# A change to a kernel

A Trainium2 kernel in raw Bass. Each change is traced through the code before it is run; then its result is given, and at the end why.

## The kernel

This version passes the check below. Parts that the changes do not touch are left out, as marked.

~~~python
import math
from contextlib import ExitStack
import numpy as np
import concourse.bass as bass
from concourse import mybir
F32 = mybir.dt.float32
F16 = mybir.dt.float16
F32R = mybir.dt.float32r
ALU = mybir.AluOpType
ACT = mybir.ActivationFunctionType
P = 128
BANK = 512
EPS = 1e-5
GB = 8
SKIPS = (2, 3, 4)
W_SCALE = 2.0 ** 6
A_SCALE = 2.0 ** 4
H_SCALE = 2.0 ** 14
GATES_FIRST = ("i", "g", "o")
GATES_NEXT = ("i", "g", "f", "o")
GATE_AT = {"i": 0, "f": 1, "g": 2, "o": 3}
LSTM_JOBS = [("lstm", 1, c) for c in range(2)] + [("lstm", p, k) for p in SKIPS for k in range(p)]
def gates_of(job):
    return GATES_FIRST if job[1] == 1 or job[2] == 0 else GATES_NEXT
def columns_of(job):
    return BANK if job[1] == 1 else GB * (P // job[1])
def matmul_us(columns, passes):
    return passes * (columns / 2.4 + 2.5) / 1e3
ROUNDED_US = 0.235
MIX_US = 2 * matmul_us(2 * P + 7, 1)
WIDE_US = 2 * matmul_us(2 * BANK, 1)
def vector_us(columns, rate=1):
    return (77 + columns / rate) / 960 - 0.01
def scalar_us(columns, pointers):
    return (51 + 93 * pointers + columns / 1.2) / 1e3
FRONT_PAIRED = 3
BACK_WIDE = 2
LAST_APART = True
def front_stage(paired=False):
    ops, bank_free = [], None
    for stage, parts, before in (("mix0", 4, None), ("lin0", 1, "mix0"), ("lin1", 4, "lin0"), ("mix1", 4, "lin1")):
# ... lines 42 to 57 left out
BANK_OF = {"i": 0, "g": 1, "f": 2, "o": 0}
def bank_of(job, gate):
    return 2 if gate == "o" and gates_of(job) == GATES_FIRST else BANK_OF[gate]
def bank_reader(job, gate):
    return [n for n in gates_of(job) if bank_of(job, n) == BANK_OF[gate]][-1]
# ... lines 63 to 121 left out
        after = ("back", "mixed_low", min(n, 1)) if wide else ("back", "z_stats", n - 1) if n else ("back", "mixed_low", 1)
# ... lines 123 to 141 left out
def count_signals():
    total, at = {}, {}
    for _, op, _, _ in front_stage() + lstm_stage() + back_stage():
        name = signal_of(op)
        if name:
            total[name] = total.get(name, 0) + 1
            at[op] = total[name]
    return total, at
EARLIER = {
# ... lines 151 to 160 left out
SIGNAL_US = {"PE": {"ACT": 0.21, "DVE": 0.2, "PE": 4.0}, "ACT": {"PE": 0.29, "DVE": 0.16},
             "DVE": {"PE": 0.18, "DVE": 0.13, "ACT": 0.13, "POOL": 0.16}, "POOL": {"DVE": 0.2}}
AHEAD = {("DVE", "odd"): 0.1, ("DVE", "even"): 0.1, ("DVE", "front"): 0.3, ("DVE", "back"): -0.15,
         ("ACT", "back"): 0.4}
AHEAD_KIND = {("ACT", "mix0", "out"): 0.75, ("ACT", "lin0", "out"): -0.05, ("ACT", "lstm", 3): 0.05,
              ("ACT", "back", "z_stored"): -0.15, ("DVE", "back", "residual"): 0.1, ("DVE", "back", "stats"): 0.05}
AHEAD_LAST = {("back", 3): 0.15, ("front", 1): 0.1, ("back", 1): -0.2, ("front", 0): -0.05, ("odd", 0): -0.05}
AHEAD_OP = {
# ... lines 169 to 280 left out
def ahead(engine, stream, op, from_last):
    kind = op[0][0:2] if isinstance(op[0], tuple) else op[0:2]
    return (AHEAD_OP.get((engine, stream, op), 0) + AHEAD.get((engine, stream), 0) + AHEAD_KIND.get((engine, *kind), 0)
            + AHEAD_LAST.get((stream, from_last), 0))
# ... lines 285 to 293 left out
    at = dict.fromkeys(queue, 0)
# ... lines 295 to 319 left out
def cut_order(halves):
    order = plan_order(halves)
    cuts = [t for t, q, op in order["PE"] if op == ("mix0", "product", 0, 0) and q % 2 == 0]
    chunks = {e: [[(q - 2 * k, op) for t, q, op in ops
                   if (k == 0 or t >= cuts[k]) and (k + 1 == len(cuts) or t < cuts[k + 1])]
                  for k in range(len(cuts))] for e, ops in order.items()}
    runs = [(k0, k1) for k0 in range(1, len(cuts)) for k1 in range(k0 + 1, len(cuts))
            if all(c[k] == c[k0] for c in chunks.values() for k in range(k0, k1))
            and all(q + 2 * k0 >= by for c in chunks.values() for q, op in c[k0] for by, _ in EARLIER.get(op, ()))]
    return chunks, max(runs, key=lambda r: r[1] - r[0])
def gnn_lstm_kernel(nc, x, adj, adjT, w0, b0_rep, w1, b1_rep, wih1, b_ih, b_hh, wr, gw1, gw2, vec1, vec2, out):
    HALVES = x.shape[0]
    GROUPS = HALVES // 2
    HW = GB * P
    CHUNKS = HALVES * 2
    PER, AT = count_signals()
    CHUNK_OF, (LOOP_FROM, LOOP_TO) = cut_order(HALVES)
    x1_dram = nc.dram_tensor("x1_kept", [HALVES, P, HW], F32, kind="Internal").ap()
    with ExitStack() as ctx:
        def sb(name, shape, dt=F32):
            return ctx.enter_context(nc.sbuf_tensor(name, shape, dt))
        def sem(name):
            return ctx.enter_context(nc.semaphore(name))
# ... lines 343 to 362 left out
        small = sb("small", [P, 16])
        neg_half = sb("neg_half", [P, GB])
        z = sb("z", [P, CHUNKS, 2, BANK])
        z_moments = sb("z_moments", [P, 2, CHUNKS, 6])
        x_front = sb("x_front", [P, 2, BANK])
        mixed = sb("mixed", [P, 2, BANK])
        h0T_at = nc.sbuf_base
        h0T = sb("h0T", [P, 2, BANK])
        h1_lo = nc.alloc_sbuf_tensor_at("h1_lo", [P, 2, BANK], F32R, offset=h0T_at)
        h1_hi = sb("h1_hi", [P, 2, BANK], F32R)
        def two(name, shape, dt=F32):
            return [sb(f"{name}{h}", shape, dt) for h in range(2)]
        h_hi = two("h_hi", [P, P, GB], F16)
        h_lo = two("h_lo", [P, P, GB], F16)
        s_hi = two("s_hi", [P, BANK], F16)
        s_lo = two("s_lo", [P, BANK], F16)
        acts = {n: two(f"gate_{n}", [P, BANK]) for n in "igfo"}
        cell = two("cell", [P, BANK])
        rows_sb = sb("rows_sb", [P, 2, BANK])
        normed_sb = sb("normed_sb", [P, 2, BANK])
        rows = rows_sb
        normed = normed_sb
        scale_diag, shift_diag, ones = (h0T[:, 0, n * P:(n + 1) * P] for n in range(3))
        shapes = (("bn", (GB, 6)), ("comb", (3, GB)), ("veps", (GB,)), ("rstd", (GB,)), ("mean_rstd", (GB,)))
        terms = {name: [sb(name, [P, *shape])[:]] for name, shape in shapes}
        for u in range(1, 4):
            at = 96 * (u - 1)
            for name, shape in shapes:
                size = math.prod(shape)
                t = acts["i"][0][:, at:at + size]
                terms[name].append(t.rearrange("p (a n) -> p a n", a=shape[0]) if len(shape) > 1 else t)
                at += size
        bn, comb, veps, rstd, mean_rstd = (terms[name] for name, _ in shapes)
        mv = sb("mv", [P, 2, 2])
        w_stage = z[:, 0:len(SKIPS), :, :]
        gw1_stage = z[:, len(SKIPS), 0, 0:2 * P].rearrange("p (j n) -> p j n", j=2)
        wih1_stage = z[:, len(SKIPS), 1, 0:3 * P].rearrange("p (j n) -> p j n", j=3)
        gate_bank = [[ctx.enter_context(nc.psum_tensor(f"gate_bank{h}{n}", [P, BANK], F32)) for n in range(3)]
                     for h in range(2)]
        front_bank = ctx.enter_context(nc.psum_tensor("front_bank", [P, BANK], F32))
        back_bank = ctx.enter_context(nc.psum_tensor("back_bank", [P, BANK], F32))
        setup_bank = gate_bank[1][2]
        row_bank = [gate_bank[0][0:2], gate_bank[1][0:2], [gate_bank[0][2], gate_bank[1][2]],
                    [front_bank, back_bank]]
        sem_adjT = sem("adjT_loaded")
# ... lines 408 to 425 left out
        S = {name: [sem(f"{name}{h}") for h in range(2)] if name in lstm_signals else sem(name) for name in PER}
# ... lines 427 to 436 left out
        last_z_stored = sem("last_z_stored")
        early_moments = sem("early_z_moments")
        sem_bn1 = sem("bn1_step")
        sem_bn1_pow = sem("bn1_pow")
        bn1_mean = sem("bn1_mean")
        r_ready = sem("r_ready")
        r_split = sem("r_split")
        r_high = sem("r_high")
        w2_ready = sem("w2_ready")
        z2_full = [sem(f"z2_full{m}") for m in range(4)]
        z2_kept = [sem(f"z2_kept{m}") for m in range(4)]
        z2_early = sem("early_z2_moments")
        sem_bn2 = sem("bn2_step")
        sem_bn2_pow = sem("bn2_pow")
        z2_terms = sem("z2_terms_ready")
        x1_back = sem("x1_back")
        x1_back_end = sem("x1_back_end")
        bn2_mean = sem("bn2_mean")
        y_full = [sem(f"y_full{u}") for u in range(4)]
        y_mom = [sem(f"y_moments{u}") for u in range(4)]
        y_rstd = [sem(f"y_rstd{u}") for u in range(4)]
        y_norm = [sem(f"y_normed{u}") for u in range(4)]
        y_last = sem("y_last_normed")
        y_here = sem("y_normed_by_vector")
        y_out = sem("y_stored")
        y_shift = [sem(f"y_shift{u}") for u in range(4)]
        def signal(ins, op, h):
            name = signal_of(op)
            ins.then_inc(S[name][h] if name in lstm_signals else S[name], 1)
        def wait(eng, op, g, h):
            name = signal_of(op)
            if name in lstm_signals:
                eng.wait_ge(S[name][h], g * PER[name] + AT[op])
            else:
                eng.wait_ge(S[name], g * (2 * PER[name]) + (h * PER[name] + AT[op]))
        def wait_earlier(eng, op, g, h, by):
            h_then = (h - by) % 2
            g_then = g + (h - by) // 2 if (h - by) // 2 else g
            if not (isinstance(g_then, int) and g_then < 0):
                wait(eng, op, g_then, h_then)
        def loads(g, h, extra=0):
            return g * 32 + (16 * h + 16 + extra)
        def run(eng, engine, emit):
            def chunk(k, at):
                for q, op in CHUNK_OF[engine][at]:
                    emit(op, k + q // 2 if q // 2 else k, q % 2)
            for k in range(LOOP_FROM):
                chunk(k, k)
            with eng.Fori(LOOP_FROM, LOOP_TO) as k:
                chunk(k, LOOP_FROM)
            for k in range(LOOP_TO, len(CHUNK_OF[engine])):
                chunk(k, k)
        def paired(g, h):
            return isinstance(g, int) and 2 * g + h < FRONT_PAIRED
        def wide(g, h):
            return isinstance(g, int) and 2 * g + h >= HALVES - BACK_WIDE
        def agg(n):
            both = rows[:, n, :].bitcast(F16)
            return both[:, 0:BANK], both[:, BANK:2 * BANK]
        def front_to(g, h, n):
            return back_bank if paired(g, h) and n == 1 else front_bank
        def back_to(g, h, n):
            return gate_bank[0][n - 1] if wide(g, h) and n else back_bank
# ... lines 500 to 502 left out
        TURN = 8
        FIRST_SPLIT, SPLIT = (7,), (2, 6, 7)
        FIRST_RELUS, RELU_ORDER = (0, 1, 2, 3, 4, 7, 5, 6), (2, 0, 1, 6, 3, 4, 7, 5)
        def split_parts(c, k, j):
            return 2 * k + j + 1 if isinstance(c, int) and c == 0 else (
                c * (2 * len(SPLIT)) + (2 * k + j + 1 - 2 * (len(SPLIT) - len(FIRST_SPLIT))))
        def turn_order(c):
            return (FIRST_SPLIT, FIRST_RELUS) if isinstance(c, int) and c == 0 else (SPLIT, RELU_ORDER)
# ... lines 511 to 514 left out
        LAST = HALVES // 4 - 1
        free_at_start = [z2_kept, y_norm]
        FIRST_LOADS, LOADS = 4, 8
        STAY_WARM = 20
        WARM_UP = 8
        block = ctx.enter_context(nc.Block())
        def flat(t):
            return t.rearrange("p a n -> p (a n)")
        def last_z_bank(n):
            return last_bank[(0, 2, 1, 3)[n]]
        def half_of(dram, g, h):
            if isinstance(g, int):
                return dram[2 * g + h]
            return dram[bass.ds(2 * g + h, 1)].rearrange("o p n -> p (o n)")
        def x1_at(g, h):
            return z[:, bass.ds(4 * g + 2 * h, 2), 1, :]
        @block.sync
        def _(sp):
            sp.dma_start(x_front[:, 0, :], x[0][:, 0:BANK]).then_inc(sem_x_first, 16)
            sp.dma_start(x_front[:, 1, :], x[0][:, BANK:2 * BANK]).then_inc(sem_x, 16)
            for dst, src in ((adj_sb[:], adj), (w0_sb[:], w0), (bias0[:], b0_rep),
                             (w1_sb[:], w1)):
                sp.dma_start(dst, src).then_inc(sem_first, 16)
            for dst, src in ((bias1[:], b1_rep), (lstm_bias[:], b_ih), (bhh_sb[:], b_hh), (wih1_stage, wih1),
                             (gw1_stage, gw1), (gw2_sb[:], gw2), (v1_sb[:], vec1), (v2_sb[:], vec2)):
                sp.dma_start(dst, src).then_inc(sem_loaded, 16)
            sp.dma_start(w_stage, wr).then_inc(sem_wr, 16)
            sp.dma_start(flat(rows[:]), x[0]).then_inc(sem_xb, 16)
            def next_front(g, h):
                wait(sp, ("mix0", "product", 1, 3), g, h)
                g_next, h_next = (g, 1) if h == 0 else (g + 1, 0)
                sp.dma_start(flat(x_front[:]), half_of(x, g_next, h_next)).then_inc(sem_x, 16)
            def back(g, h, more=True):
                wait(sp, ("back", "normed", 1), g, h)
                sp.dma_start(half_of(x1_dram, g, h), flat(normed[:])).then_inc(sem_kept, 16)
                if more:
                    wait(sp, ("back", "z", 3), g, h)
                    g_next, h_next = (g, 1) if h == 0 else (g + 1, 0)
                    sp.dma_start(flat(rows[:]), half_of(x, g_next, h_next)).then_inc(sem_xb, 16)
            for q in range(4):
                next_front(q // 2, q % 2)
# ... lines 556 to 562 left out
            back(GROUPS - 3, 1)
            for q in range(HALVES - 4, HALVES - 1):
                back(q // 2, q % 2, q + 2 < HALVES)
            sp.wait_ge(last_normed, 2)
            sp.dma_start(x1_dram[HALVES - 1], flat(normed[:])).then_inc(sem_kept, 16)
            sp.wait_ge(sem_kept, 16 * HALVES)
            def fetch_x1(g, h, signal):
                for c in range(2):
                    sp.wait_ge(z2_full[2 * h + c], g + 1)
                sp.dma_start(x1_at(g, h), half_of(x1_dram, g, h).rearrange("p (a n) -> p a n", a=2)
                             ).then_inc(signal, 16)
            with sp.Fori(0, GROUPS - 1) as g:
                for h in range(2):
                    fetch_x1(g, h, x1_back)
            for h in range(2):
                fetch_x1(GROUPS - 1, h, x1_back_end)
            def store(t, u):
                g, h = 2 * t + u // 2, u % 2
                sp.wait_ge(y_norm[u], t + 2)
                sp.dma_start(half_of(out, g, h).rearrange("p (a n) -> p a n", a=2), x1_at(g, h)).then_inc(y_out, 16)
            with sp.Fori(0, LAST) as t:
                for u in range(4):
                    store(t, u)
            for u in range(2):
                store(LAST, u)
            sp.wait_ge(y_here, 1)
            store(LAST, 2)
            for n in range(2):
                if n == 0:
                    sp.wait_ge(y_last, 1)
                else:
                    sp.wait_ge(y_here, 2)
                sp.dma_start(out[HALVES - 1][:, n * BANK:(n + 1) * BANK], z[:, CHUNKS - 2 + n, 1, :]
                             ).then_inc(y_out, 16)
            sp.wait_ge(y_out, 16 * (HALVES + 1))
        @block.gpsimd
        def _(pool):
            for pair in free_at_start:
                for s in pair:
                    pool.sem_inc(s, 1)
            nc.gpsimd.memset(ident[:], 0.0).then_inc(sem_ident, 1)
            nc.gpsimd.memset(neg_half[:], -0.5).then_inc(sem_ident, 1)
            pool.wait_ge(sem_ident, 2)
            nc.gpsimd.affine_select(out=ident[:], in_=ident[:], compare_op=ALU.not_equal, fill=1.0, base=0,
                                    pattern=[[-1, P]], channel_multiplier=1).then_inc(sem_ident, 1)
            pool.wait_ge(sem_degree, 4)
            nc.gpsimd.tensor_tensor(small[:, 3:4], small[:, 2:3], neg_half[:, 0:1], ALU.pow).then_inc(sem_setup_pool, 1)
            def emit(op, g, h):
                wait(pool, ("back", "moments", 2), g, h)
                signal(nc.gpsimd.tensor_tensor(rstd[0][:], veps[0][:], neg_half[:], ALU.pow), op, h)
            run(pool, "POOL", emit)
            for n in range(2):
                at = slice(4 * n, 4 * n + 4)
                pool.wait_ge(last_moments, 4 * n + 4)
                nc.gpsimd.tensor_tensor(rstd[0][:, at], veps[0][:, at], neg_half[:, at], ALU.pow).then_inc(last_rstd, 1)
            pool.wait_ge(sem_bn1, 2)
            nc.gpsimd.tensor_tensor(small[:, 6:8], small[:, 4:6], neg_half[:, 0:2], ALU.pow).then_inc(sem_bn1_pow, 1)
            for c in range(CHUNKS // TURN):
                split, relus = turn_order(c)
                for k, m in enumerate(split):
                    parts = r_parts[SPLIT.index(m)]
                    pool.wait_ge(r_ready, c * (2 * TURN) + (2 * relus.index(m) + 2))
                    if c > 1 or (c and m in FIRST_SPLIT):
                        pool.wait_ge(z2_full[m % 4], (c - 1) * (TURN // 4) + (m // 4 + 1))
                    for j in range(2):
                        nc.gpsimd.tensor_copy(parts[:, j, 0:BANK], z[:, c * TURN + m, j, :]).then_inc(r_high, 1)
                    for j in range(2):
                        pool.wait_ge(r_high, split_parts(c, k, j))
                        nc.gpsimd.tensor_tensor(parts[:, j, BANK:2 * BANK], z[:, c * TURN + m, j, :],
                                                parts[:, j, 0:BANK], ALU.subtract).then_inc(r_split, 1)
            pool.wait_ge(sem_bn2, 2)
            nc.gpsimd.tensor_tensor(small[:, 13:14], small[:, 12:13], neg_half[:, 0:1], ALU.pow).then_inc(sem_bn2_pow, 1)
            def row_powers(t, u, at=slice(0, GB), seen=0):
                first_twice = 1 if u == 0 and not seen and not (isinstance(t, int) and t == 0) else 0
                done = t + 1 + first_twice + seen
                pool.wait_ge(y_mom[u], 4 * done)
                nc.gpsimd.tensor_tensor(rstd[u][:, at], veps[u][:, at], neg_half[:, at], ALU.pow).then_inc(y_rstd[u], 1)
                pool.wait_ge(y_rstd[u], done)
                nc.gpsimd.tensor_tensor(mean_rstd[u][:, at], comb[u][:, 2, at], rstd[u][:, at], ALU.mult
                                        ).then_inc(y_shift[u], 1)
            row_powers(0, 0, slice(0, 4))
            row_powers(0, 0, slice(4, 8), 1)
            for u in range(1, 4):
                row_powers(0, u)
            for t in range(1, LAST + 1):
                for u in range(4):
                    row_powers(t, u)
        def window(t, p, k):
            nw = P // p
            return t[:, k:k + p * (nw - 1) + 1:p, :]
        def by_node(t):
            return t.rearrange("p (w b) -> p w b", b=GB)
        @block.tensor
        def _(pe):
            mm = nc.tensor.matmul
            def keep_warm(bank, count):
                for _ in range(count):
                    mm(bank[:], s_hi[0][:, 0:P], s_hi[0][:], start=True, stop=True)
# ... lines 661 to 778 left out
                def high_part(dst, w, v, start):
                    mm(dst, w[0], v[0], start=start, stop=False)
                    mm(dst, w[1], v[0], start=False, stop=False)
# ... lines 782 to 830 left out
            def z2_turn(c):
                split, relus = turn_order(c)
                for m in range(TURN):
                    to = z2_bank[m % 4][:]
                    pe.wait_ge(z2_kept[m % 4], c * (TURN // 4) + (m // 4 + 1))
                    if m in split:
                        parts = r_parts[SPLIT.index(m)]
                        pe.wait_ge(r_split, split_parts(c, split.index(m), 1))
                        for j in range(2):
                            high, low = parts[:, j, 0:BANK], parts[:, j, BANK:2 * BANK]
                            mm(to, w2_hi[:, j, :], high, start=(j == 0), stop=False)
                            mm(to, w2_lo[:, j, :], high, start=False, stop=False)
                            last = mm(to, w2_hi[:, j, :], low, start=False, stop=(j == 1))
                    else:
                        for j in range(2):
                            pe.wait_ge(r_ready, c * (2 * TURN) + (2 * relus.index(m) + j + 1))
                            last = mm(to, gw2_sb[:, j, :],
                                      z[:, bass.ds(c * TURN + m, 1), j, :].rearrange("p o n -> p (o n)"),
                                      start=(j == 0), stop=(j == 1))
                    last.then_inc(z2_full[m % 4], 1)
            z2_turn(0)
            with pe.Fori(1, CHUNKS // TURN) as c:
                z2_turn(c)
            def x1_rows(t, u, n, first):
                return mm(row_bank[u][n][:], ident[:],
                          z[:, bass.ds(8 * t + (2 * u + n), 1), 1, :].rearrange("p o n -> p (o n)"),
                          start=first, stop=not first, skip_group_check=True)
            def shift_in(to, stop=False):
                for b in range(4):
                    last = mm(to[:, b * P:(b + 1) * P], ones, shift_diag, start=False, stop=stop and b == 3,
                              skip_group_check=True)
                return last
            def z2_rows(t, u, n, b, stop):
                at = slice(b * P, (b + 1) * P)
                return mm(row_bank[u][n][:, at],
                          z[:, 8 * t + 2 * u + n, 0, at], scale_diag,
                          start=False, stop=stop, skip_group_check=True)
            def rows_out(t, u, x1_there=()):
                pe.wait_ge(y_norm[u], t + 1)
                for n in range(2):
                    if n not in x1_there:
                        x1_rows(t, u, n, True)
                    shift_in(row_bank[u][n])
                    for b in range(4):
                        last = z2_rows(t, u, n, b, b == 3)
                    last.then_inc(y_full[u], 1)
            pe.wait_ge(x1_back, 16 * (HALVES - 2))
            for u in range(2):
                pe.wait_ge(z2_kept[u], CHUNKS // 4 + 1)
            for u, n in ((0, 0), (0, 1), (1, 0)):
                x1_rows(0, u, n, True)
            for m in range(2, 4):
                pe.wait_ge(z2_kept[m], CHUNKS // 4 + 1)
            pe.wait_ge(z2_terms, 2)
            for b in range(4):
                z2_rows(0, 0, 0, b, False)
            pe.wait_ge(z2_terms, 3)
            for n in range(2):
                if n:
                    for b in range(4):
                        z2_rows(0, 0, n, b, False)
                shift_in(row_bank[0][n], True).then_inc(y_full[0], 1)
            rows_out(0, 1, (0,))
            for u in range(2, 4):
                rows_out(0, u)
            pe.wait_ge(x1_back_end, 32)
            for t in range(1, HALVES // 4):
                for u in range(4):
                    rows_out(t, u)
        @block.scalar
        def _(act):
            activation = nc.scalar.activation
            act.dma_start(adjT_sb[:], adjT).then_inc(sem_adjT, 16)
            act.wait_ge(sem_zeros, 1)
            activation(small[:, 0:1], s_hi[0][:, 0:1], ACT.Sigmoid)
            def weights_high(s):
                activation(w_hi[:, s], w_stage[:, s], ACT.Copy, scale=W_SCALE).then_inc(sem_high, 1)
            def first_weights():
                act.wait_ge(sem_wr, 16)
                weights_high(0)
            def other_weights():
                weights_high(1)
                weights_high(2)
                activation(gw1_hi[:], gw1_stage, ACT.Copy, scale=W_SCALE).then_inc(sem_high, 1)
            first_pair = {(0, ("mix1", "out", 1)): first_weights, (1, ("lin0", "out", 1)): other_weights}
            def emit(op, g, h):
                emit_one(op, g, h)
                if isinstance(g, int) and g == 0 and (h, op) in first_pair:
                    first_pair[h, op]()
            def emit_one(op, g, h):
                if isinstance(op[0], tuple):
                    job, what = op[0:2]
                    n = columns_of(job)
# ... lines 924 to 965 left out
            for n in range(2):
                act.wait_ge(last_mix, n + 1)
                activation(agg(n)[0], last_mix_bank[n][:], ACT.Copy).then_inc(last_mixed, 1)
            for n in range(4):
                act.wait_ge(last_z_stats, n + 1)
# ... lines 971 to 975 left out
            def relus(c):
                for m in turn_order(c)[1]:
                    for j in range(2):
                        at = z[:, bass.ds(c * TURN + m, 1), j, :].rearrange("p o n -> p (o n)")
                        activation(at, at, ACT.Relu, bias=small[:, 10 + j:11 + j], scale=small[:, 8 + j:9 + j]
                                   ).then_inc(r_ready, 1)
            relus(0)
            with act.Fori(1, CHUNKS // TURN) as c:
                relus(c)
            def normed_rows(t, u, first=0, count=GB):
                for k in range(first, first + count):
                    n, b = k // 4, k % 4
                    at = z[:, bass.ds(8 * t + (2 * u + n), 1), 1, b * P:(b + 1) * P]
                    ins = activation(at.rearrange("p o n -> p (o n)"), row_bank[u][n][:, b * P:(b + 1) * P],
                                     ACT.Identity, bias=mean_rstd[u][:, k:k + 1], scale=rstd[u][:, k:k + 1])
                return ins
            for n in range(2):
                act.wait_ge(y_shift[0], n + 1)
                ins = normed_rows(0, 0, 4 * n, 4)
            ins.then_inc(y_norm[0], 1)
            for u in range(1, 4):
                act.wait_ge(y_shift[u], 1)
                normed_rows(0, u).then_inc(y_norm[u], 1)
            with act.Fori(1, LAST) as t:
                for u in range(4):
                    act.wait_ge(y_shift[u], t + 1 + (u == 0))
                    normed_rows(t, u).then_inc(y_norm[u], 1)
            for u in range(4):
                act.wait_ge(y_shift[u], LAST + 1 + (u == 0))
                normed_rows(LAST, u, 0, GB if u < 2 else 4).then_inc(y_last if u == 3 else y_norm[u], 1)
        @block.vector
        def _(dve):
            ve = nc.vector
            ve.memset(s_hi[0][:], 0.0).then_inc(sem_zeros, 1)
            dve.wait_ge(sem_adjT, 16)
            dve.wait_ge(sem_first, 16 * FIRST_LOADS)
            dve.wait_ge(sem_ident, 3)
            scratch = normed_sb
            ve.tensor_copy(ident16[:], ident[:])
            ve.tensor_tensor(scratch[:, 0, 0:P], adj_sb[:], ident[:], ALU.mult)
            ve.tensor_tensor(scratch[:, 0, P:2 * P], adj_sb[:], adjT_sb[:], ALU.add)
            ve.tensor_tensor(adj_sb[:], adj_sb[:], ident[:], ALU.add).then_inc(sem_degree, 1)
            dve.wait_ge(sem_degree, 1)
            ve.tensor_tensor(scratch[:, 1, 0:P], scratch[:, 0, P:2 * P], scratch[:, 0, 0:P], ALU.subtract
                             ).then_inc(sem_degree, 1)
            dve.wait_ge(sem_degree, 2)
            ve.reduce_sum(small[:, 1:2], scratch[:, 1, 0:P], mybir.AxisListType.X).then_inc(sem_degree, 1)
            dve.wait_ge(sem_degree, 3)
            ve.tensor_scalar_add(small[:, 2:3], small[:, 1:2], 1.0).then_inc(sem_degree, 1)
# ... lines 1025 to 1027 left out
            def over4(t):
                return t[:].unsqueeze(1).broadcast_to([P, 4, P])
            def split_input_weights():
                dve.wait_ge(sem_loaded, 16 * LOADS)
                ve.tensor_copy(wih1_hi[:], wih1_stage).then_inc(sem_wih, 1)
                dve.wait_ge(sem_wih, 1)
                ve.tensor_tensor(wih1_lo[:], wih1_stage, wih1_hi[:].bitcast(F32), ALU.subtract).then_inc(sem_wih, 1)
                ve.tensor_tensor(lstm_bias[:], lstm_bias[:], bhh_sb[:], ALU.add).then_inc(sem_setup, 1)
                dve.wait_ge(sem_setup_pool, 1)
                ve.tensor_scalar(normed_sb[:, 1, P:2 * P], ident[:], small[:, 3:4], None, ALU.mult).then_inc(sem_setup, 1)
            def split_weights(s):
                if s == 0:
                    dve.wait_ge(sem_wr, 16)
                dve.wait_ge(sem_high, s + 1)
                for m in range(2):
                    last = ve.scalar_tensor_tensor(out=w_lo[:, s, m, :], in0=w_stage[:, s, m, :], scalar=W_SCALE,
                                                   in1=w_hi[:, s, m, :], op0=ALU.mult, op1=ALU.subtract)
                last.then_inc(sem_split, 1)
            def prepare_back():
                dve.wait_ge(sem_high, 4)
                ve.scalar_tensor_tensor(out=gw1_lo[:], in0=gw1_stage, scalar=W_SCALE, in1=gw1_hi[:], op0=ALU.mult,
                                        op1=ALU.subtract).then_inc(sem_split, 1)
            def scale_ahat():
                dve.wait_ge(sem_setup_pe, 2)
                ve.tensor_scalar(ahatT[:], setup_bank[:, 0:P], small[:, 3:4], A_SCALE, ALU.mult, ALU.mult).then_inc(sem_ahat, 1)
# ... lines 1053 to 1083 left out
            def row_stats(t, bn_t, n):
                for b in range(4):
                    last = ve.bn_stats(bn_t[:, 4 * n + b, :], t[:, b * P:(b + 1) * P])
                return last
# ... lines 1088 to 1100 left out
            def normalize(src, dst, comb_t, rstd_t, n):
                for b in range(4 * n, 4 * n + 4):
                    at = slice(b * P, (b + 1) * P)
                    last = ve.tensor_scalar(flat(dst[:])[:, at], flat(src[:])[:, at], comb_t[:, 2, b:b + 1],
                                            rstd_t[:, b:b + 1], ALU.subtract, ALU.mult)
                return last
            def back_rows(op, g, h):
# ... lines 1108 to 1120 left out
                elif what == "normed":
                    if n == 0:
                        wait(dve, ("back", "rstd"), g, h)
                        if isinstance(g, int):
                            if 2 * g + h > 0:
# ... lines 1126 to 1175 left out
            def early_aggregate(j):
                ve.bn_aggr(mv[:, j, :], z_moments[:, j, 0:CHUNKS - 2, :].rearrange("p c s -> p (c s)")
                           ).then_inc(early_moments, 1)
            wait(dve, ("back", "z_stats", 3), GROUPS - 1, 0)
            dve.wait_ge(sem_x, 16 * HALVES)
            for n in range(2):
                at = slice(4 * n, 4 * n + 4)
                dve.wait_ge(last_tokens, n + 1)
                ve.scalar_tensor_tensor(out=rows[:, n, :], in0=last_mix_bank[n][:], scalar=1.0 / H_SCALE,
                                        in1=x_front[:, n, :], op0=ALU.mult, op1=ALU.add).then_inc(last_residual, 1)
                dve.wait_ge(last_residual, n + 1)
                row_stats(rows[:, n, :], bn[0], n).then_inc(last_moments, 1)
                for step in range(3):
                    dve.wait_ge(last_moments, 4 * n + step + 1)
                    row_moments(bn[0][:, at, :], comb[0][:, :, at], veps[0][:, at], step).then_inc(last_moments, 1)
            dve.wait_ge(sem_kept, 16 * (HALVES - 1))
            for n in range(2):
                dve.wait_ge(last_rstd, n + 1)
                normalize(rows, normed, comb[0], rstd[0], n).then_inc(last_normed, 1)
            for n in range(2):
                early_aggregate(n)
                dve.wait_ge(last_mixed, n + 1)
                high, low = agg(n)
                ve.tensor_tensor(low, last_mix_bank[n][:], high, ALU.subtract).then_inc(last_low, 1)
            dve.wait_ge(early_moments, 2)
            ve.memset(z_moments[:, :, CHUNKS - 3, 3:4], BANK * (CHUNKS - 2.0))
# ... lines 1202 to 1209 left out
            for j in range(2):
                last = ve.bn_aggr(mv[:, j, :], z_moments[:, j, :, :].rearrange("p c s -> p (c s)")[:, 6 * (CHUNKS - 2) - 3:])
            last.then_inc(sem_bn1, 1)
            dve.wait_ge(sem_bn1, 1)
            scale = 1.0 / (W_SCALE * A_SCALE)
            ve.tensor_scalar(small[:, 4:6], mv[:, 0:2, 1], scale ** 2, EPS, ALU.mult, ALU.add).then_inc(sem_bn1, 1)
            ve.scalar_tensor_tensor(out=small[:, 14:16], in0=mv[:, 0:2, 0], scalar=-scale, in1=v1_sb[:, 0, :],
                                    op0=ALU.mult, op1=ALU.subtract).then_inc(bn1_mean, 1)
            dve.wait_ge(bn1_mean, 1)
            ve.tensor_tensor(small[:, 12:14], small[:, 14:16], v1_sb[:, 1, :], ALU.mult).then_inc(bn1_mean, 1)
            dve.wait_ge(bn1_mean, 2)
            dve.wait_ge(sem_bn1_pow, 1)
            ve.tensor_tensor(small[:, 8:10], small[:, 6:8], v1_sb[:, 1, :], ALU.mult)
            for j in range(2):
                last = ve.scalar_tensor_tensor(out=small[:, 10 + j:11 + j], in0=small[:, 12 + j:13 + j],
                                               scalar=small[:, 6 + j:7 + j], in1=v1_sb[:, 2, j:j + 1],
                                               op0=ALU.mult, op1=ALU.add)
            last.then_inc(sem_bn1, 1)
            ve.memset(ones, 1.0).then_inc(z2_terms, 1)
            ve.tensor_scalar(gw2_sb[:], gw2_sb[:], W_SCALE, None, ALU.mult).then_inc(w2_ready, 1)
            dve.wait_ge(w2_ready, 1)
            ve.tensor_copy(w2_hi, gw2_sb[:]).then_inc(w2_ready, 1)
            dve.wait_ge(w2_ready, 2)
            ve.tensor_tensor(w2_lo, gw2_sb[:], w2_hi, ALU.subtract).then_inc(w2_ready, 1)
            def z2_stats(c, m):
                dve.wait_ge(z2_full[m], c + 1)
                return ve.bn_stats(z_moments[:, 0, bass.ds(4 * c + m, 1), :].rearrange("p o s -> p (o s)"), z2_bank[m][:])
            def keep_z2(c, m):
                ve.tensor_scalar(z[:, bass.ds(4 * c + m, 1), 0, :].rearrange("p o n -> p (o n)"),
                                 z2_bank[m][:], 1.0 / W_SCALE, v2_sb[:, 0:1], ALU.mult, ALU.add).then_inc(z2_kept[m], 1)
            def z2_triples(c):
                return z_moments[:, 0, :, :].rearrange("p c s -> p (c s)")[:, max(6 * c - 3, 0):]
            def early_z2(c0, c1, turn):
                dve.wait_ge(z2_early, 3 * turn + 1)
                ve.bn_aggr(mv[:, 0, :], z2_triples(c0)[:, 0:6 * (c1 - c0) + (3 if c0 else 0)]).then_inc(z2_early, 1)
                dve.wait_ge(z2_early, 3 * turn + 2)
                ve.memset(z_moments[:, 0, c1 - 1, 3:4], float(BANK * c1))
                ve.tensor_copy(z_moments[:, 0, c1 - 1, 4:5], mv[:, 0, 0:1])
                ve.tensor_scalar(z_moments[:, 0, c1 - 1, 5:6], mv[:, 0, 1:2], float(BANK * c1), None, ALU.mult
                                 ).then_inc(z2_early, 1)
            QUARTERS = CHUNKS // 4
            with dve.Fori(0, QUARTERS // 2) as c:
                for m in range(4):
                    z2_stats(c, m)
# ... lines 1254 to 1276 left out
            ve.scalar_tensor_tensor(out=small[:, 14:15], in0=mv[:, 0, 0:1], scalar=-1.0 / W_SCALE, in1=v2_sb[:, 0:1],
                                    op0=ALU.mult, op1=ALU.subtract).then_inc(bn2_mean, 1)
            dve.wait_ge(bn2_mean, 1)
            ve.tensor_tensor(small[:, 15:16], small[:, 14:15], v2_sb[:, 1:2], ALU.mult).then_inc(bn2_mean, 1)
# ... lines 1281 to 1284 left out
            ve.scalar_tensor_tensor(out=small[:, 2:3], in0=small[:, 15:16], scalar=small[:, 13:14], in1=v2_sb[:, 2:3],
                                    op0=ALU.mult, op1=ALU.add).then_inc(sem_bn2, 1)
            def row_steps(bn_t, comb_t, veps_t, step):
                mean_e, m2_e, mean_o, m2_o = (bn_t[:, :, n] for n in (1, 2, 4, 5))
                apart, m2, minus_mean = (comb_t[:, n, :] for n in range(3))
                if step == 0:
                    ve.scalar_tensor_tensor(out=m2, in0=m2_e, scalar=P * EPS, in1=m2_o, op0=ALU.add, op1=ALU.add)
                    return ve.tensor_tensor(apart, mean_e, mean_o, ALU.subtract)
                if step == 1:
                    ve.scalar_tensor_tensor(out=minus_mean, in0=apart, scalar=-0.5, in1=mean_o, op0=ALU.mult,
                                            op1=ALU.subtract)
                    return ve.scalar_tensor_tensor(out=veps_t, in0=apart, scalar=0.25, in1=apart, op0=ALU.mult,
                                                   op1=ALU.mult)
                return ve.scalar_tensor_tensor(out=veps_t, in0=m2, scalar=1.0 / P, in1=veps_t, op0=ALU.mult,
                                               op1=ALU.add)
            def row_terms(t, u, sets=range(2), seen=0, between=()):
                first_twice = 1 if u == 0 and not seen and not (isinstance(t, int) and t == 0) else 0
                at = slice(4 * sets[0], 4 * sets[-1] + 4)
                for n in sets:
                    dve.wait_ge(y_full[u], 2 * t + n + 1)
                    last = row_stats(row_bank[u][n], bn[u], n)
                last.then_inc(y_mom[u], 1)
                for step in range(3):
                    dve.wait_ge(y_mom[u], 4 * (t + first_twice + seen) + step + 1)
                    row_steps(bn[u][:, at, :], comb[u][:, :, at], veps[u][:, at], step).then_inc(y_mom[u], 1)
                    if between:
                        between[step]()
            dve.wait_ge(sem_bn2, 3)
            for k, to in enumerate((scale_diag, shift_diag)):
                ve.tensor_scalar(to, ident[:], small[:, 1 + k:2 + k], None, ALU.mult).then_inc(z2_terms, 1)
            row_terms(0, 0, (0,))
            row_terms(0, 0, (1,), 1)
            for u in range(1, 4):
                row_terms(0, u)
            with dve.Fori(1, LAST) as t:
                for u in range(4):
                    row_terms(t, u)
            for u in range(4):
                row_terms(LAST, u)
            for u in range(2, 4):
                dve.wait_ge(y_shift[u], LAST + 1)
                for b in range(4):
                    last = ve.tensor_scalar(z[:, 8 * LAST + 2 * u + 1, 1, b * P:(b + 1) * P],
                                            row_bank[u][1][:, b * P:(b + 1) * P], rstd[u][:, 4 + b:5 + b],
                                            mean_rstd[u][:, 4 + b:5 + b], ALU.mult, ALU.add)
                last.then_inc(y_here, 1)
        return nc
INPUTS = ("x", "adj", "adjT", "w0", "b0_rep", "w1", "b1_rep", "wih1", "b_ih", "b_hh", "wr", "gw1", "gw2",
          "vec1", "vec2")
def kernel(**inputs):
    import concourse.bacc as bacc
    from concourse.bass_utils import run_bass_kernel_spmd
    a = {k: np.asarray(v) for k, v in inputs.items()}
    x = a["x"]
    nb = x.shape[0]
    wih, whh = a["L0_gnn_Wih"], a["L0_gnn_Whh"]
    laid = {
        "x": x.reshape(nb // GB, GB, P, P).transpose(0, 2, 1, 3).reshape(nb // GB, P, GB * P),
        "adj": a["adj"],
        "adjT": a["adj"].T,
        "w0": a["L0_gnn_Wg0"],
        "b0_rep": np.broadcast_to(a["L0_gnn_bg0"][None, :], (P, P)),
        "w1": a["L0_gnn_Wg1"],
        "b1_rep": np.broadcast_to(a["L0_gnn_bg1"][None, :], (P, P)),
        "wih1": np.stack([wih[0, GATE_AT[n] * P:(GATE_AT[n] + 1) * P].T for n in GATES_FIRST], axis=1),
        "b_ih": a["L0_gnn_bih"].reshape(4, 4, P).transpose(2, 0, 1),
# ... lines 1351 to 1359 left out
    for name in INPUTS:
        arrays[f"in_{name}"] = np.ascontiguousarray(laid[name])
        args.append(nc.dram_tensor(f"in_{name}", arrays[f"in_{name}"].shape, F32, kind="ExternalInput").ap())
    out = nc.dram_tensor("out", (nb // GB, P, GB * P), F32, kind="ExternalOutput").ap()
# ... lines 1364 to 1367 left out
~~~

## The check

Each version is built for the chip and then run in the instruction-level simulator with its race detector on. The run must end, and the outputs must be finite and agree with the reference within bounds. A version can fail by a data race, a semaphore race, a deadlock, NaN or inf, wrong values, a read of memory that it has not written, or a refusal by the build. The simulator fills memory that was never written with NaN and refuses most reads of bytes that still belong to an earlier tile.

## Change 1, to the kernel above

~~~diff
--- before.py
+++ after.py
@@ -6,6 +6,7 @@
 F32 = mybir.dt.float32
 F16 = mybir.dt.float16
 F32R = mybir.dt.float32r
+BF16 = mybir.dt.bfloat16
 ALU = mybir.AluOpType
 ACT = mybir.ActivationFunctionType
 P = 128
@@ -383,6 +384,8 @@
         rows = rows_sb
         normed = normed_sb
         scale_diag, shift_diag, ones = (h0T[:, 0, n * P:(n + 1) * P] for n in range(3))
+        shift_parts, part_weights = (h0T[:, 1, 0:P].bitcast(BF16)[:, n * P:(n + 1) * P] for n in range(2))
+        shift_left = h0T[:, 1, P:2 * P]
         shapes = (("bn", (GB, 6)), ("comb", (3, GB)), ("veps", (GB,)), ("rstd", (GB,)), ("mean_rstd", (GB,)))
         terms = {name: [sb(name, [P, *shape])[:]] for name, shape in shapes}
         for u in range(1, 4):
@@ -449,6 +452,8 @@
         sem_bn2 = sem("bn2_step")
         sem_bn2_pow = sem("bn2_pow")
         z2_terms = sem("z2_terms_ready")
+        shift_row = sem("shift_row_ready")
+        shift_split = sem("shift_split")
         x1_back = sem("x1_back")
         x1_back_end = sem("x1_back_end")
         bn2_mean = sem("bn2_mean")
@@ -457,7 +462,7 @@
         y_rstd = [sem(f"y_rstd{u}") for u in range(4)]
         y_norm = [sem(f"y_normed{u}") for u in range(4)]
         y_last = sem("y_last_normed")
-        y_here = sem("y_normed_by_vector")
+        y_here = [sem(f"y_normed_by_vector{u}") for u in range(4)]
         y_out = sem("y_stored")
         y_shift = [sem(f"y_shift{u}") for u in range(4)]
         def signal(ins, op, h):
@@ -579,19 +584,21 @@
             def store(t, u):
                 g, h = 2 * t + u // 2, u % 2
                 sp.wait_ge(y_norm[u], t + 2)
+                if not (isinstance(t, int) and t == 0):
+                    sp.wait_ge(y_here[u], t)
                 sp.dma_start(half_of(out, g, h).rearrange("p (a n) -> p a n", a=2), x1_at(g, h)).then_inc(y_out, 16)
-            with sp.Fori(0, LAST) as t:
+            for u in range(4):
+                store(0, u)
+            with sp.Fori(1, LAST) as t:
                 for u in range(4):
                     store(t, u)
-            for u in range(2):
+            for u in range(3):
                 store(LAST, u)
-            sp.wait_ge(y_here, 1)
-            store(LAST, 2)
             for n in range(2):
                 if n == 0:
                     sp.wait_ge(y_last, 1)
                 else:
-                    sp.wait_ge(y_here, 2)
+                    sp.wait_ge(y_here[3], LAST)
                 sp.dma_start(out[HALVES - 1][:, n * BANK:(n + 1) * BANK], z[:, CHUNKS - 2 + n, 1, :]
                              ).then_inc(y_out, 16)
             sp.wait_ge(y_out, 16 * (HALVES + 1))
@@ -855,7 +862,11 @@
                 return mm(row_bank[u][n][:], ident[:],
                           z[:, bass.ds(8 * t + (2 * u + n), 1), 1, :].rearrange("p o n -> p (o n)"),
                           start=first, stop=not first, skip_group_check=True)
-            def shift_in(to, stop=False):
+            def shift_in(to, parts, stop=False):
+                if parts:
+                    return mm(to[:].rearrange("p (b n) -> p b n", n=P), part_weights,
+                              shift_parts.rearrange("p (o n) -> p o n", o=1).broadcast_to((P, 4, P)),
+                              start=False, stop=stop, skip_group_check=True)
                 for b in range(4):
                     last = mm(to[:, b * P:(b + 1) * P], ones, shift_diag, start=False, stop=stop and b == 3,
                               skip_group_check=True)
@@ -865,12 +876,16 @@
                 return mm(row_bank[u][n][:, at],
                           z[:, 8 * t + 2 * u + n, 0, at], scale_diag,
                           start=False, stop=stop, skip_group_check=True)
-            def rows_out(t, u, x1_there=()):
+            def rows_out(t, u, x1_there=(), first=()):
                 pe.wait_ge(y_norm[u], t + 1)
+                if not (isinstance(t, int) and t < 2):
+                    pe.wait_ge(y_here[u], t - 1)
                 for n in range(2):
                     if n not in x1_there:
                         x1_rows(t, u, n, True)
-                    shift_in(row_bank[u][n])
+                    if n not in first:
+                        pe.wait_ge(shift_split, 4)
+                    shift_in(row_bank[u][n], n not in first)
                     for b in range(4):
                         last = z2_rows(t, u, n, b, b == 3)
                     last.then_inc(y_full[u], 1)
@@ -881,20 +896,23 @@
                 x1_rows(0, u, n, True)
             for m in range(2, 4):
                 pe.wait_ge(z2_kept[m], CHUNKS // 4 + 1)
-            pe.wait_ge(z2_terms, 2)
+            pe.wait_ge(z2_terms, 3)
             for b in range(4):
                 z2_rows(0, 0, 0, b, False)
-            pe.wait_ge(z2_terms, 3)
+            pe.wait_ge(z2_terms, 4)
             for n in range(2):
                 if n:
                     for b in range(4):
                         z2_rows(0, 0, n, b, False)
-                shift_in(row_bank[0][n], True).then_inc(y_full[0], 1)
-            rows_out(0, 1, (0,))
+                shift_in(row_bank[0][n], False, True).then_inc(y_full[0], 1)
+            mm(row_bank[3][1][:, 0:P], ones, shift_diag, start=True, stop=True).then_inc(shift_row, 1)
+            rows_out(0, 1, (0,), (0,))
             for u in range(2, 4):
                 rows_out(0, u)
+            for u in range(4):
+                rows_out(1, u)
             pe.wait_ge(x1_back_end, 32)
-            for t in range(1, HALVES // 4):
+            for t in range(2, HALVES // 4):
                 for u in range(4):
                     rows_out(t, u)
         @block.scalar
@@ -989,6 +1007,8 @@
                     ins = activation(at.rearrange("p o n -> p (o n)"), row_bank[u][n][:, b * P:(b + 1) * P],
                                      ACT.Identity, bias=mean_rstd[u][:, k:k + 1], scale=rstd[u][:, k:k + 1])
                 return ins
+            act.wait_ge(shift_row, 1)
+            activation(shift_parts, row_bank[3][1][:, 0:P], ACT.Copy).then_inc(shift_split, 1)
             for n in range(2):
                 act.wait_ge(y_shift[0], n + 1)
                 ins = normed_rows(0, 0, 4 * n, 4)
@@ -999,10 +1019,10 @@
             with act.Fori(1, LAST) as t:
                 for u in range(4):
                     act.wait_ge(y_shift[u], t + 1 + (u == 0))
-                    normed_rows(t, u).then_inc(y_norm[u], 1)
+                    normed_rows(t, u, 0, GB - 1).then_inc(y_norm[u], 1)
             for u in range(4):
                 act.wait_ge(y_shift[u], LAST + 1 + (u == 0))
-                normed_rows(LAST, u, 0, GB if u < 2 else 4).then_inc(y_last if u == 3 else y_norm[u], 1)
+                normed_rows(LAST, u, 0, GB - 1 if u < 2 else 4).then_inc(y_last if u == 3 else y_norm[u], 1)
         @block.vector
         def _(dve):
             ve = nc.vector
@@ -1226,6 +1246,8 @@
                                                op0=ALU.mult, op1=ALU.add)
             last.then_inc(sem_bn1, 1)
             ve.memset(ones, 1.0).then_inc(z2_terms, 1)
+            ve.memset(part_weights[0:64], 1.0 / 64)
+            ve.memset(part_weights[64:128], 1.0 / 32).then_inc(z2_terms, 1)
             ve.tensor_scalar(gw2_sb[:], gw2_sb[:], W_SCALE, None, ALU.mult).then_inc(w2_ready, 1)
             dve.wait_ge(w2_ready, 1)
             ve.tensor_copy(w2_hi, gw2_sb[:]).then_inc(w2_ready, 1)
@@ -1309,25 +1331,45 @@
                     row_steps(bn[u][:, at, :], comb[u][:, :, at], veps[u][:, at], step).then_inc(y_mom[u], 1)
                     if between:
                         between[step]()
+            def rows_here(t, u, first=GB - 1):
+                dve.wait_ge(y_shift[u], t + 1 + (u == 0))
+                for k in range(first, GB):
+                    at = slice((k - 4) * P, (k - 3) * P)
+                    last = ve.tensor_scalar(z[:, bass.ds(8 * t + (2 * u + 1), 1), 1, at].rearrange("p o n -> p (o n)"),
+                                            row_bank[u][1][:, at], rstd[u][:, k:k + 1], mean_rstd[u][:, k:k + 1],
+                                            ALU.mult, ALU.add)
+                last.then_inc(y_here[u], 1)
+            shift_there = row_bank[3][1][:, 0:P]
+            def split_middle():
+                dve.wait_ge(shift_split, 1)
+                ve.tensor_tensor(shift_left[96:128], shift_there[96:128], shift_parts[96:128], ALU.subtract
+                                 ).then_inc(shift_split, 1)
+            def split_left():
+                dve.wait_ge(shift_split, 2)
+                ve.tensor_tensor(shift_parts[64:128], shift_there[64:128], shift_parts[64:128], ALU.subtract
+                                 ).then_inc(shift_split, 1)
+            def split_last():
+                dve.wait_ge(shift_split, 3)
+                ve.tensor_tensor(shift_parts[96:128], shift_left[96:128], shift_parts[96:128], ALU.subtract
+                                 ).then_inc(shift_split, 1)
             dve.wait_ge(sem_bn2, 3)
             for k, to in enumerate((scale_diag, shift_diag)):
                 ve.tensor_scalar(to, ident[:], small[:, 1 + k:2 + k], None, ALU.mult).then_inc(z2_terms, 1)
-            row_terms(0, 0, (0,))
+            row_terms(0, 0, (0,), 0, (split_middle, split_left, split_last))
             row_terms(0, 0, (1,), 1)
             for u in range(1, 4):
                 row_terms(0, u)
+            row_terms(1, 0)
             with dve.Fori(1, LAST) as t:
-                for u in range(4):
+                for u in range(1, 4):
                     row_terms(t, u)
-            for u in range(4):
+                    rows_here(t, u - 1)
+                row_terms(t + 1, 0)
+                rows_here(t, 3)
+            for u in range(1, 4):
                 row_terms(LAST, u)
-            for u in range(2, 4):
-                dve.wait_ge(y_shift[u], LAST + 1)
-                for b in range(4):
-                    last = ve.tensor_scalar(z[:, 8 * LAST + 2 * u + 1, 1, b * P:(b + 1) * P],
-                                            row_bank[u][1][:, b * P:(b + 1) * P], rstd[u][:, 4 + b:5 + b],
-                                            mean_rstd[u][:, 4 + b:5 + b], ALU.mult, ALU.add)
-                last.then_inc(y_here, 1)
+                rows_here(LAST, u - 1, GB - 1 if u < 3 else 4)
+            rows_here(LAST, 3, 4)
         return nc
 INPUTS = ("x", "adj", "adjT", "w0", "b0_rep", "w1", "b1_rep", "wih1", "b_ih", "b_hh", "wr", "gw1", "gw2",
           "vec1", "vec2")
~~~

### Trace

1. Hunks in order.
- `BF16` is named.
- `shift_parts`, `part_weights`: bf16 [128,128] views of bytes 0-255 and 256-511 of `h0T[:, 1, :]`; `shift_left`: fp32, bytes 512-1023.
- New semaphores `shift_row`, `shift_split`; `y_here` becomes four.
- SP: `store` waits on `y_here[u] >= t`; t = 0 is peeled.
- PE: `shift_in` gains one bf16 matmul; `rows_out` waits on `y_here`, `shift_split`; the `z2_terms` waits rise by 1; a new matmul writes `row_bank[3][1][:, 0:P]`; t = 1 moves before `x1_back_end`.
- ACT: Copy into `shift_parts`; 7 blocks instead of 8 for t >= 1.
- DVE: two memsets, three split steps, `rows_here`, reordered loop.

2. `z2_terms`. DVE increments: `ones` 1, second `part_weights` memset 2, `scale_diag` 3, `shift_diag` 4. PE waits 3 before `z2_rows` and 4 before `shift_in`; the counts match. The first memset has no increment and precedes the second on the same FIFO queue. `h0T[:, 1]` shares bytes with `h1_lo`. Its last front-stage reader is left out; the memsets follow the bn1 steps, which come after the last half's back stage.

3. Values. `ones.T @ shift_diag` gives S[n] on every partition. `shift_parts` = hi on all 128. `split_middle`: left = S - hi on 96-127. `split_left`: partitions 64-127 become mid = bf16(S - hi). `split_last`: 96-127 become left - mid. The product is 64·hi/64 + 32·mid/32 + 32·lo/32, which is S to about 24 bits. The weights are exact in bf16.

4. Legality. `split_last` has two SBUF inputs, both starting at partition 96. The other two take one PSUM input each. The matmul output is [128,4,128] fp32, one bank. The moving operand has a step-0 middle dimension; the Trainium skill does not say whether that is refused.

5. `shift_split`: ACT 1, then DVE 2, 3, 4, each step waiting on the one before. Can it deadlock? PE increments `shift_row` before `rows_out(0, 1, (0,), (0,))`; its n = 0 skips the wait and n = 1 waits for 4. DVE reaches the splits inside `row_terms(0, 0, (0,), ...)`, needing `y_full[0] >= 1` and ACT's Copy, both earlier. No cycle forms. Each waited value has one possible producer.

6. `row_bank[3][1]` is `back_bank`. The new write follows the waits on all four `z2_kept`, so any z2 reads are finished. ACT reads it after `shift_row`; DVE reads it after `shift_split >= 1`, so after ACT. The next PE write is in `rows_out(0, 3)`, behind `pe.wait_ge(shift_split, 4)`. The `start=True` clears bits only in that bank, where no group is open.

7. `y_here[u]` gains 1 per `rows_here(t, u)` for t = 1..LAST, so it equals t afterwards. `store(1, u)` waits for 1, `store(LAST, 2)` for LAST, the final store for `y_here[3] >= LAST`. `rows_out(2, u)` waits for 1, the read of trip 1. `y_norm[u]` is t + 2 after ACT's trip t. Block coverage: ACT k = 0..6 and DVE k = 7; at LAST, u = 2 and 3, ACT 0..3 and DVE 4..7, since `GB - 1 if u < 3 else 4` gives 4 for u - 1 = 2. Every block is written once.

8. DVE order for cycles. `rows_here(1, 0)` needs `y_shift[0] >= 3`: Pool gives 2 at t = 0 and a third after `row_terms(1, 0)`, already issued. `row_terms(t + 1, 0)` needs `rows_out(t + 1, 0)`, which needs `y_here[0] >= t`, given earlier in the same trip. `rows_here(t, 3)` needs only Pool's (t, 3). For `row_terms(t + 1, 0)` with a register t, `first_twice` is 1, as for `row_terms(1, 0)`. Pool's rewrite of `rstd[u]` for t + 1 follows `row_terms(t + 1, u)`, which lies after `rows_here(t, u)`.

9. `x1_back_end` moved behind t = 1. It covers group GROUPS - 1, halves HALVES - 2 and HALVES - 1, read at t = LAST. The SP lines with `GROUPS - 3` after four `next_front` calls, and the peeled loops, point to LAST >= 2. Trip 1 reads halves 4-7, under `x1_back >= 16 * (HALVES - 2)`. With HALVES >= 12 this holds; the input shape is not printed.

10. Do ACT and DVE now read one PSUM bank at once? At t = 1, u = 0 ACT passes `act.wait_ge(y_shift[0], 3)` and reads `row_bank[0][0]` for k = 0..3, then `row_bank[0][1]` columns 0-383 for k = 4..6. DVE's `rows_here(1, 0)` passes `dve.wait_ge(y_shift[u], t + 1 + (u == 0))`, the same value 3, and reads `row_bank[0][1]` columns 384-511 on all 128 partitions. DVE has no wait on `y_norm[0]`, and ACT has none on `y_here[0]`.

11. Is there an indirect order? Before `rows_here(1, 0)` DVE runs `row_terms(1, 1)`, which needs `y_full[1]` for t = 1, so `rows_out(1, 1)`, so `y_norm[1] >= 2`: ACT's trip (0, 1) only. PE's earlier `rows_out(1, 0)` needs ACT's (0, 0). Neither reaches ACT's (1, 0). For `rows_here(t, 3)`, `row_terms(t + 1, 0)` implies ACT's (t, 0), not (t, 3). The two reads are unordered on every middle trip.

12. Does that count as a fault? The Trainium skill, "PSUM — Partial Sum Buffer", states that a ScalarE read and a VectorE read of one bank and quadrant collide even at disjoint columns, raising an error and giving wrong data, and that guarding goes by bank, not address. The old split kept the engines apart: at LAST, ACT read bank n = 0 (`count` 4) and DVE bank n = 1. The old `row_stats` reads were ordered before ACT through `y_mom` and `y_shift`. The new 7 + 1 split puts both engines in bank n = 1, and ACT's three blocks there come late in its trip, about when DVE finishes `row_terms(t, u + 1)`.

13. SBUF side: ACT writes `z[.., 1, 0:384]` and DVE `z[.., 1, 384:512]` of the same chunk, disjoint bytes, both after `x1_rows` read them by way of `y_full`.

14. Weighing. Counts, values and waits close. The open items are the step-0 moving operand, with no printed ground for refusal, and the unordered reads of `row_bank[u][1]` by ACT and DVE, unordered on every schedule from t = 1, u = 0. Both accesses are reads of different bytes, so a detector that works by address alone would let it through, and that keeps a pass quite possible. The forecast is a PSUM bank conflict between `normed_rows(1, 0, 0, GB - 1)` and `rows_here(1, 0)`.

Verdict before the run: it fails with a data race (chance of passing: 42 in 100).

### Result

The version failed with a data race.

~~~text
PsumBankConflict: PSUM bank conflict (core 0): DVE READ(gate_bank01) and the earlier Activation READ(gate_bank01) both use PSUM bank 1, partitions 0-31, and nothing orders them: the earlier instruction is Activation instruction #1102 and engine DVE is only synchronized with Activation instructions through #1079.
Prior Instruction I-6406 : ACT Activation out=[dt.float32@z_set:R[Activation_tmp_6404][[32768, 128], [1, 128]]] in=[dt.float32@gate_bank01_set+256:[[512, 128], [1, 128]], dt.float32@mean_rstd_set+6:[[8, 128], [1, 1]], dt.float32@rstd_set+6:[[8, 128], [1, 1]], 0] func=ActivationFunctionType.Identity  update:S[y_normed0]++1
Current Instruction I-9142 : DVE TensorScalarPtr out=[dt.float32@z_set:R[DVE_tmp_9140][[32768, 128], [1, 128]]] in=[dt.float32@gate_bank01_set+384:[[512, 128], [1, 128]], dt.float32@rstd_set+7:[[8, 128], [1, 1]], dt.float32@mean_rstd_set+7:[[8, 128], [1, 1]]] op0=AluOpType.mult reverse0=False op1=AluOpType.add reverse1=False apply_transpose=False is_tensor_scalar_addr=False is_scalar_tensor_tensor=False is_tensor_tensor_scan=False negate_second_output=False  update:S[y_normed_by_vector0]++1
~~~

## Trying a fix

Steps 10 to 12 found this: I-6406 is ACT's block k = 6 of `gate_bank01` (+256), I-9142 DVE's k = 7 (+384). DVE's synchronization reaches ACT #1079, not #1102. `rows_here` must wait for ACT's same-trip `y_norm[u]`, including LAST for u = 0 and 1; this keeps the split.

~~~diff
--- before.py
+++ after.py
@@ -1334,4 +1334,6 @@
             def rows_here(t, u, first=GB - 1):
                 dve.wait_ge(y_shift[u], t + 1 + (u == 0))
+                if first == GB - 1:
+                    dve.wait_ge(y_norm[u], t + 2)
                 for k in range(first, GB):
                     at = slice((k - 4) * P, (k - 3) * P)
~~~

`y_norm[u]` starts at 1 from Pool and gains one per ACT trip, so t + 2 covers ACT's last read of the bank. ACT needs only `y_shift`, fed by `row_terms` already issued, so no cycle forms. At LAST, u = 2 and 3 use separate banks and skip the wait; u = 3 signals `y_last`. The next bank write already waits on `y_here`. The remaining risk is a later hidden fault in the reordered loop or in the values. Chance of passing: 88 in 100.

The patched version passed the check.

The pass confirms that waiting for `y_norm[u]` at t + 2 removes the conflict; the patched version was not run on a chip. It cures the fault: ACT's last block read comes before DVE's read on trips 1 and 2 and at LAST for u = 0 and 1. It gives up any overlap of DVE's block k = 7 with ACT's blocks of the same rows, and keeps the 7 + 1 split.

## Why change 1 failed

The rule is one engine at a time per PSUM bank and 32-partition quadrant. The Trainium skill, "PSUM — Partial Sum Buffer", includes read against read at disjoint columns.

In the original kernel ACT read all 8 blocks, except at LAST for u = 2 and 3, where ACT took `row_bank[u][0]` and DVE `row_bank[u][1]`.

A chip would be harmed whenever the reads overlap: the page measures status 1004 and wrong read data.

The trace in hindsight. Steps 10 to 12 decided it, with the right pair and cause.

Step 7, "`y_norm[u]` is t + 2 after ACT's trip t", fails at t = LAST, u = 3. That increment goes to `y_last`, and `y_norm[3]` stays at LAST + 1 = 4. The patched version does not wait on it there, because `first` is 4. Step 1, "7 blocks instead of 8 for t >= 1", also overlooks t = LAST, u = 2 and 3, where ACT takes 4 blocks before and after the change.

Doubts settled:
- Step 14: the checker reports two reads of one bank and quadrant at different columns.
- Step 9: the step 32768 of `z` gives CHUNKS = 32, HALVES = 16, LAST = 3.
- Step 4: the build accepted the step-0 operand; on a chip, not run.

Steps 2 and 6 rested on left-out lines (the last reader of `h1_lo`, `z2_bank`). The timing remark in step 12 was a guess.

To carry over. When the evacuation of a PSUM tile is split between ScalarE and VectorE, map each engine's blocks to banks and quadrants. Two reads of one bank and quadrant by the two engines need an order, even at disjoint columns: a wait of one engine on the other's read, or a chain of waits that leads from one read to the other. Two waits on the same signal of a third engine do not order them.
